# A change to a kernel

A Trainium2 kernel in raw Bass. Each change is traced through the code before it is run; then its result is given, and at the end why.

## The inputs

From the reference program:

~~~python
kernel_name = 'mk_decoder_postln_d1_seqx_r2_c735e5'
~~~

The reference program's inputs, by name, type and shape:

~~~text
x: float32 [16, 224, 512]
ctx_1024: float32 [16, 750, 512]
L0_attn_Wq: float32 [32, 32]
L0_attn_Wk: float32 [32, 32]
L0_attn_Wv: float32 [32, 32]
L0_attn_Wu: float32 [512, 512]
L0_attn_bu: float32 [512]
L0_xattn_Wq: float32 [512, 512]
L0_xattn_bq: float32 [512]
L0_xattn_Wk: float32 [512, 512]
L0_xattn_bk: float32 [512]
L0_xattn_Wv: float32 [512, 512]
L0_xattn_bv: float32 [512]
L0_ffn_wf: float32 [512, 512]
L0_ffn_uf: float32 [512, 512]
L0_ffn_bf: float32 [512]
L0_ffn_wi: float32 [512, 512]
L0_ffn_ui: float32 [512, 512]
L0_ffn_bi: float32 [512]
L0_ffn_wc: float32 [512, 512]
L0_ffn_uc: float32 [512, 512]
L0_ffn_bc: float32 [512]
L0_ffn_wo: float32 [512, 512]
L0_ffn_uo: float32 [512, 512]
L0_ffn_bo: float32 [512]
L0_ffn_in_c: float32 [512]
~~~

## The kernel

This version passes the check below. Parts that the changes do not touch are left out, as marked.

~~~python
from contextlib import ExitStack
from dataclasses import dataclass
import numpy as np
import concourse.bass as bass
from concourse import mybir
F32 = mybir.dt.float32
F32R = mybir.dt.float32r
BF16 = mybir.dt.bfloat16
U16 = mybir.dt.uint16
ALU = mybir.AluOpType
ACT = mybir.ActivationFunctionType
AX = mybir.AxisListType
B, T, D = 16, 224, 512
H, C = 16, 32
TC = 2
R = T // TC
KC = D // 128
# ... lines 18 to 20 left out
G = 4
# ... lines 22 to 24 left out
def wait(eng, sem, value):
    if not (isinstance(value, int) and value <= 0):
        eng.wait_ge(sem, value)
def within(n, end):
    return not isinstance(n, int) or 0 <= n < end
def load_weight(sp, buffer, landed, dram):
    sp.dma_start(buffer[:], dram.rearrange("(k p) e -> p k e", p=128)).then_inc(landed, 16)
def self_attention(nc, io, x1, raw, raw_in, shared, banks):
    with ExitStack() as ctx:
        def sb(name, shape, dt=F32):
            return ctx.enter_context(nc.sbuf_tensor("a_" + name, shape, dt))
        def sem(name):
            return ctx.enter_context(nc.semaphore("a_" + name))
        identity = shared.identity
        identity_b = sb("identity_b", [R, R], BF16)
        mask = sb("mask", [R, 2, R], BF16)
        wq4 = sb("wq4", [C, G, C])
        wk4 = sb("wk4", [C, G, C])
        a_diag = sb("a_diag", [128, 128])
        wv_diag = sb("wv_diag", [128, 128])
# ... lines 45 to 54 stand in the diff
        zs = sb("zs", [128, NG, T])
        nmax = sb("nmax", [R, 2, TC, G])
        rsum = sb("rsum", [R, 2, TC, G])
        rinv = sb("rinv", [R, 2, TC, G])
        p0, p1 = shared.p0, shared.p1
        pt0 = sb("pt0", [R, 2, G, T])
        pt1 = sb("pt1", [R, 2, G, R])
        yt_hi = sb("yt_hi", [128, 2, NG, T], F32R)
        yt_lo = sb("yt_lo", [128, 2, NG, T], F32R)
        r = sb("r", [R, TC, D])
        stats = sb("stats", [R, TC, 6])
        mv = sb("mv", [R, TC, 2])
        veps = sb("veps", [R, TC, 1])
        mhalf = shared.mhalf
        rstd = sb("rstd", [R, TC, 1])
        xn = sb("xn", [R, TC, D])
        ps_s, ps_t, ps_w, ps_z = banks[:, 0:G, :], banks[:, G:G + 2, :], banks[:, G + 2, :], banks[:, G + 3, :]
        bk_all = shared.bk_all
        ones = sb("ones", [128, R])
        bq = sb("bq", [128, KC, 1])
        bk = sb("bk", [128, KC, 1])
        const_ready = sem("const_ready")
        bias_in = sem("bias_in")
        spread = sem("spread")
        job_mm = sem("job_mm")
        job_round = sem("job_round")
        job_done = sem("job_done")
        wv_round = sem("wv_round")
        w_in = sem("w_in")
        wu_in = sem("wu_in")
        diag_in = sem("diag_in")
        bu_in = sem("bu_in")
# ... lines 87 to 93 stand in the diff
        z_done = sem("z_done")
        zc_done = sem("zc_done")
        s_done = sem("s_done")
        max_done = sem("max_done")
        exp_done = sem("exp_done")
        rinv_done = sem("rinv_done")
        norm_done = sem("norm_done")
        t_done = sem("t_done")
        ptd_done = sem("ptd_done")
        pta_done = sem("pta_done")
        pv_done = sem("pv_done")
        yh_done = sem("yh_done")
        yl_done = sem("yl_done")
        wu_done = sem("wu_done")
        r_done = shared.r_done
        stats_done = sem("stats_done")
        mv_done = sem("mv_done")
# ... lines 111 to 122 left out
        WU, KB, MP = 0, KC, KC + 1
        JOBS = MP + KC
        def sync(sp):
            def columns(b, odd):
# ... lines 127 to 129 left out
                sp.dma_start(xt[:, odd, :, :], io["xt"][b].rearrange("(g p) t -> p g t", p=128)).then_inc(xt_in[odd], 16)
            def rows(b, odd):
# ... lines 132 to 134 left out
                sp.dma_start(xrow[:, odd, :, :], io["x"][b].rearrange("(c p) d -> p c d", p=R)).then_inc(xrow_in[odd], 16)
            def residual_rows(b, odd):
                if not within(b, B):
                    return
                wait(sp, r_done, TC * (b - 1))
                sp.dma_start(xres[:, odd, :, :], io["x"][b].rearrange("(c p) d -> p c d", p=R)).then_inc(xres_in[odd], 16)
            def store(b):
                if not within(b, B):
                    return
                sp.wait_ge(xn_done, TC * (b + 1))
                sp.dma_start(x1[b].rearrange("(c p) d -> p c d", p=R), xn[:]).then_inc(stored, 16)
            def step(b, odd):
                columns(b + 1, 1 - odd)
                residual_rows(b - 1, 1 - odd)
                store(b - 3)
                rows(b + 1, 1 - odd)
            columns(0, 0)
            for j in range(G):
                sp.dma_start(wq4[:, j, :], io["wq"]).then_inc(w_in, 16)
                sp.dma_start(wk4[:, j, :], io["wk"]).then_inc(w_in, 16)
            load_weight(sp, wu_raw, wu_in, io["wu_t"])
# ... lines 156 to 164 stand in the diff
            rows(0, 0)
            load_weight(sp, raw[0], raw_in[0], io["xwq"])
            columns(1, 1)
            load_weight(sp, raw[1], raw_in[1], io["xwk"])
            rows(1, 1)
            load_weight(sp, raw[2], raw_in[2], io["xwv_t"])
            sp.dma_start(shared.bv_all[:], io["xbv"].rearrange("(a d) -> a d", a=1).to_broadcast((R, D))).then_inc(shared.bv_in, 16)
            for b in range(1, 4):
                step(b, b % 2)
            with sp.Fori(2, B // 2 - 1) as i:
                for odd in range(2):
                    step(2 * i + odd, odd)
            step(B - 2, B % 2)
            sp.dma_start(shared.ct_raw[:], io["ct"][0].rearrange("(k p) t -> p k t", p=128)).then_inc(shared.ct_in, 16)
            sp.dma_start(shared.cx_raw[:], io["cx"][0].rearrange("(c p) d -> p c d", p=XR)).then_inc(shared.cx_in, 16)
            sp.wait_ge(stored, 16 * (B - 5))
            sp.dma_start(shared.x1_raw[:], x1[0].rearrange("(c p) d -> p c d", p=R)).then_inc(shared.x1_in, 16)
            step(B - 1, (B - 1) % 2)
            step(B, B % 2)
            sp.wait_ge(s_done, G * STEPS)
            sp.wait_ge(stored, 16 * 2)
            sp.dma_start(shared.x1_odd[:], x1[1].rearrange("(c p) d -> p c d", p=R)).then_inc(shared.x1_odd_in, 16)
# ... lines 187 to 193 stand in the diff
                if not within(m, PAIRS):
                    return
                wait(pe, xt_in[odd], 16 * landed)
                wait(pe, yl_done, 2 * m - 4)
                wait(pe, zc_done, m)
                mm = pe.matmul(ps_z[:, 0:2 * T], a_diag[:], xt[:, odd, 2 * j:2 * j + 2, :], start=True, stop=True)
                if isinstance(m, int) and m in ZBIAS:
                    if m == ZBIAS[0]:
                        pe.wait_ge(bias_in, 32)
                        pe.wait_ge(raw_in[1], 16)
                        pe.wait_ge(spread, KC)
                        for k in range(KC):
                            pe.matmul(ps_z[0:R, QK:QK + 1], bk_all[:, k, :], bq[:, k, :], start=(k == 0), stop=(k == KC - 1))
                    for ck in ZBIAS_PART[m]:
                        for k in range(KC):
                            mm = pe.matmul(ps_z[:, ZB + ck:ZB + ck + 1], raw[1][:, k, 128 * ck:128 * ck + 128], bq[:, k, :],
                                           start=(k == 0), stop=(k == KC - 1))
                mm.then_inc(z_done, 1)
            def s(n, m, odd, g):
# ... lines 213 to 215 left out
                for h in range(G):
                    rows = slice(C * h, C * h + C)
                    wait(pe, exp_done, G * (n - 1) + h + 1)
                    pe.matmul(ps_s[0:R, h, 0:T], zs[rows, g, R:T], xt[rows, odd, g, :], start=True, stop=False, skip_group_check=True)
                for h in range(G):
                    rows = slice(C * h, C * h + C)
                    pe.matmul(ps_s[0:R, h, T:T + R], zs[rows, g, 0:R], xt[rows, odd, g, 0:R], start=False, stop=False,
                              skip_group_check=True)
                for h in range(G):
                    pe.matmul(ps_s[0:R, h, R:T + R], identity_b[:], mask[:, :, :], start=False, stop=True,
                              skip_group_check=True).then_inc(s_done, 1)
# ... lines 227 to 237 left out
                mm.then_inc(t_done, 1)
            def pv(n, g, odd, landed, m):
                if not within(n, STEPS):
                    return
                wait(pe, ptd_done, 2 * (n + 1))
                wait(pe, pta_done, n + 1)
                wait(pe, xrow_in[odd], 16 * landed)
                wait(pe, zc_done, min(m, PAIRS) if isinstance(m, int) else m)
                wait(pe, yl_done, n)
                for h in range(G):
                    pe.matmul(ps_z[C * h:C * h + C, 0:T], xrow[:, odd, 0, 128 * g + C * h:128 * g + C * h + C], pt0[:, g % 2, h, :],
                              start=True, stop=False, skip_group_check=True)
                for h in range(G):
                    mm = pe.matmul(ps_z[C * h:C * h + C, R:T], xrow[:, odd, 1, 128 * g + C * h:128 * g + C * h + C], pt1[:, g % 2, h, :],
                                   start=False, stop=True, skip_group_check=True)
                mm.then_inc(pv_done, 1)
            def wu(b, odd, c, first, last):
# ... lines 255 to 270 stand in the diff
                if piece == 0 and j > 0:
                    pe.wait_ge(job_done, j)
                if j < KB:
                    if j == 0:
                        pe.wait_ge(wu_in, 16)
                        pe.wait_ge(diag_in, 4 * 16)
                    pe.matmul(ps_w[:, :], wv_diag[:], wu_raw[:, j, :], start=True, stop=True).then_inc(job_mm, 1)
                    return
                if j == KB:
                    if piece == 0:
                        pe.wait_ge(raw_in[0], 16)
                        pe.wait_ge(spread, KC)
                    mm = pe.matmul(ps_w[0:R, :], bk_all[:, piece, :], raw[0][:, piece, :], start=(piece == 0), stop=(piece == KC - 1))
                else:
                    dk = j - MP
                    if dk == 0 and piece == 0:
                        pe.wait_ge(raw_in[1], 16)
                    mm = pe.matmul(ps_w[:, :], raw[0][:, piece, 128 * dk:128 * dk + 128], raw[1][:, piece, :],
# ... lines 289 to 314 left out
                        i += 1
                if ck == KC - 1:
                    mm.then_inc(shared.zt_done, 1)
            def late(n):
                if n == STEPS + 1:
                    first_turn()
                if n == STEPS + 3:
                    first_zt(0)
                    first_zt(1)
                if n == STEPS + 5:
                    first_zt(2)
                    first_zt(3)
            pe.wait_ge(prep_act, 1)
            z(0, 0, 0, 1)
            def steps(i, odd):
                b = 2 * i + odd
# ... lines 331 to 341 stand in the diff
                        late(n)
                    s(n, 2 * b + g // 2, odd, g)
                    w(0, 1)
                    pv(n - 3, (g - 3) % NG, *((odd, i + 1) if g == 3 else (1 - odd, i + odd)), 2 * b + (1, 2, 2, 3)[g])
                    w(1, 2)
                    t(n - 2, (g - 2) % NG, 1)
                    w(2, 3)
                    t(n - 2, (g - 2) % NG, 2)
                    w(3, 4)
                    if g == 0:
                        z(2 * b + 1, odd, 1, i + 1)
                    if g == 2:
                        z(2 * b + 2, 1 - odd, 0, i + odd + 1)
                    w(4, 5)
                    t(n - 1, (g - 1) % NG, 0)
                    w(5, 7)
            for b in range(4):
                steps(b // 2, b % 2)
            with pe.Fori(2, B // 2 - 1) as i:
                for odd in range(2):
                    steps(i, odd)
            for b in range(B - 2, B + 2):
# ... lines 364 to 370 stand in the diff
            a.then_inc(prep_act, 1)
            def exp(n, g, heads):
                if not within(n, STEPS):
                    return
                wait(act, t_done, 3 * (n - 3))
                for h in heads:
                    wait(act, max_done, G * n + h + 1)
                    for c in (1, 0):
                        src = ps_s[0:R, h, 0:T] if c else ps_s[0:R, h, T:T + R]
                        e = act.activation((p1 if c else p0)[:, g, h, :], src, ACT.Exp, bias=nmax[:, g % 2, c, h:h + 1],
                                           accum_out=rsum[:, g % 2, c, h:h + 1])
                    e.then_inc(exp_done, 1)
            def yh(n, g, b, odd):
                if not within(n, STEPS):
                    return
                if g == 0:
# ... lines 387 to 392 stand in the diff
                wait(act, pv_done, n - 1)
                wait(act, t_done, 3 * n + 3)
                act.activation(transposed(g, 2), unit_bank(g, 2), ACT.Copy).then_inc(pta_done, 1)
            def z_copy(m, j):
                if not within(m, PAIRS):
                    return
                wait(act, z_done, m + 1)
                wait(act, s_done, 2 * G * (m - 1))
                a = act.activation(zs[:, 2 * j:2 * j + 2, :], ps_z[:, 0:2 * T], ACT.Copy)
                if isinstance(m, int) and m in ZBIAS:
                    if m == ZBIAS[0]:
                        act.activation(shared.qk_bias[:], ps_z[0:R, QK:QK + 1], ACT.Copy)
                    ck = ZBIAS_PART[m][0]
# ... lines 406 to 414 stand in the diff
                act.activation(x_hi[:, 0:2, :], ps_s[:, 0, 0:2 * T].rearrange("p (k t) -> p k t", k=2), ACT.Copy)
                act.activation(x_hi[:, 2:4, :], ps_s[:, 1, 0:2 * T].rearrange("p (k t) -> p k t", k=2), ACT.Copy).then_inc(shared.x1th_done, 1)
                act.wait_ge(shared.ct_in, 16)
                act.wait_ge(t_done, 3 * STEPS)
                for k in range(KC):
                    act.activation(shared.ct_hi[:, k, 0:TX], shared.ct_raw[:, k, :], ACT.Copy).then_inc(shared.cth_done, 1)
            def first_z():
                z_hi, _ = shared.zt_first
                act.wait_ge(shared.zt_done, 1)
                for k in range(KC):
                    a = act.activation(z_hi[:, k, :], ps_s[:, 2 + k // 2, (k % 2) * T:(k % 2) * T + T], ACT.Identity,
                                       bias=shared.zbias[:, k:k + 1])
                a.then_inc(shared.zth_done, 1)
            def steps(b, odd):
# ... lines 429 to 434 stand in the diff
                    pt_copy(n - 2, (g - 2) % NG)
                    if isinstance(n, int) and n == STEPS + 1:
                        first_columns()
                    if g == 0:
                        z_copy(2 * b + 1, 1)
                    if g == 2:
                        z_copy(2 * b + 2, 0)
            for b in range(4):
                steps(b, b % 2)
            with act.Fori(2, B // 2 - 1) as i:
                for odd in range(2):
# ... lines 446 to 451 stand in the diff
                if not within(n, STEPS):
                    return
                for h in range(G):
                    wait(dve, s_done, G * n + h + 1)
                    dve.tensor_reduce(nmax[:, g % 2, 1, h:h + 1], ps_s[0:R, h, 0:T], AX.X, ALU.max, negate=True)
                    dve.tensor_reduce(nmax[:, g % 2, 0, h:h + 1], ps_s[0:R, h, T:T + R], AX.X, ALU.max, negate=True)\
                       .then_inc(max_done, 1)
            def inverse(n, g):
                if not within(n, STEPS):
                    return
                wait(dve, exp_done, G * (n + 1))
                wait(dve, norm_done, 2 * (n - 1))
                dve.reciprocal(rinv[:, g % 2, :, :], rsum[:, g % 2, :, :]).then_inc(rinv_done, 1)
            def pt_copy(n, g, unit):
                if not within(n, STEPS):
                    return
# ... lines 468 to 470 left out
            def yl(n, g, odd):
# ... lines 472 to 474 left out
                dve.tensor_tensor(yt_lo[:, odd, g, :], ps_z[:, 0:T], yt_hi[:, odd, g, :], ALU.subtract).then_inc(yl_done, 1)
            def residual(b, odd, c, landed):
# ... lines 477 to 481 left out
                dve.tensor_tensor(r[:, c, :], ps_w[0:R, :], xres[:, odd, c, :], ALU.add).then_inc(r_done, 1)
            def statistics(b):
                if not within(b, B):
                    return
                for c in range(TC):
                    wait(dve, r_done, TC * b + c + 1)
                    dve.bn_stats(stats[:, c, :], r[:, c, :]).then_inc(stats_done, 1)
                for c in range(TC):
                    dve.wait_ge(prep_act, 1)
                    wait(dve, stats_done, TC * b + c + 1)
                    dve.bn_aggr(mv[:, c, :], stats[:, c, :]).then_inc(mv_done, 1)
                wait(dve, mv_done, TC * (b + 1))
                dve.tensor_scalar(veps[:, :, 0], mv[:, :, 1], EPS, None, ALU.add).then_inc(veps_done, 1)
            def norm(b):
                if not within(b, B):
                    return
                wait(dve, rstd_done, b + 1)
                wait(dve, stored, 16 * b)
# ... lines 500 to 512 stand in the diff
                    dve.tensor_copy(shared.kbias[:], ps_w[0:R, :]).then_inc(job_done, 1)
                    return
                hi, lo = (w_hi[:, j, :], w_lo[:, j, :]) if j < KB else (shared.m_hi[:, j - MP, :], shared.m_lo[:, j - MP, :])
                dve.tensor_copy(hi, ps_w[:, :]).then_inc(job_round, 1)
                dve.wait_ge(job_round, j + 1 if j < KB else j)
                dve.tensor_tensor(lo, ps_w[:, :], hi, ALU.subtract).then_inc(job_done, 1)
            def early(n, middle):
                if middle and n in (0, 1):
                    job_out(WU + 2 * n)
                if not middle and n in (1, 2):
                    job_out(WU + 2 * n - 1)
                if not middle and 3 <= n <= 7:
                    job_out(KB + n - 3)
            def first_columns_low():
                x_hi, x_lo = shared.x1t_first
                dve.wait_ge(shared.x1th_done, 1)
                for k in (0, 2):
                    v = dve.tensor_tensor(x_lo[:, k:k + 2, :], ps_s[:, k // 2, 0:2 * T].rearrange("p (k t) -> p k t", k=2),
                                          x_hi[:, k:k + 2, :], ALU.subtract)
# ... lines 532 to 539 left out
            def first_z_low():
                z_hi, z_lo = shared.zt_first
                dve.wait_ge(shared.zth_done, 1)
                for k in range(KC):
                    v = dve.scalar_tensor_tensor(out=z_lo[:, k, :], in0=ps_s[:, 2 + k // 2, (k % 2) * T:(k % 2) * T + T],
                                                 scalar=shared.zbias[:, k:k + 1], in1=z_hi[:, k, :], op0=ALU.add, op1=ALU.subtract)
# ... lines 546 to 561 left out
                    smax(n, g)
                    yl(n - 3, (g - 3) % NG, y_odd)
                    if isinstance(n, int):
                        early(n, True)
                    pt_copy(n - 2, (g - 2) % NG, 1)
                    if g == 3:
                        statistics(b - 2)
                    if g == 0:
                        norm(b - 3)
                    pt_copy(n - 1, (g - 1) % NG, 0)
            for b in range(4):
                steps(b // 2, b % 2)
            with dve.Fori(2, B // 2 - 1) as i:
                for odd in range(2):
                    steps(i, odd)
            for b in range(B - 2, B + 2):
                steps(b // 2, b % 2)
# ... lines 579 to 603 stand in the diff
                    if k == 0:
                        pool.wait_ge(raw_in[2], 16)
                    pool.tensor_copy(shared.wv_hi[:, k, :], raw[2][:, k, :]).then_inc(wv_round, 1)
                    pool.wait_ge(wv_round, k + 1)
                    pool.tensor_tensor(shared.wv_lo[:, k, :], raw[2][:, k, :], shared.wv_hi[:, k, :], ALU.subtract)
            def normalise(n, g):
                if not within(n, STEPS):
                    return
                wait(pool, rinv_done, n + 1)
                for c, p, w in ((1, p1, T), (0, p0, R)):
                    inv = rinv[:, g % 2, c, :].rearrange("p (h a) -> p h a", a=1).to_broadcast((R, G, w))
                    pool.tensor_tensor(p[:, g, :, :], p[:, g, :, :], inv, ALU.mult).then_inc(norm_done, 1)
            def power(b):
                if not within(b, B):
                    return
                wait(pool, veps_done, b + 1)
                wait(pool, xn_done, TC * b)
# ... lines 621 to 632 left out
            def first_context_low():
# ... lines 634 to 636 left out
                for k in range(KC):
                    pool.wait_ge(shared.cth_done, k + 1)
                    pool.tensor_tensor(shared.ct_lo[:, k, 0:TX], shared.ct_raw[:, k, :], shared.ct_hi[:, k, 0:TX], ALU.subtract)\
# ... lines 640 to 648 left out
def cross_attention(nc, io, x1, x1_halves, x2, x2_halves, raw, raw_in, shared, opening, banks):
    with ExitStack() as ctx:
        def sb(name, shape, dt=F32):
            return ctx.enter_context(nc.sbuf_tensor("x_" + name, shape, dt))
        def sem(name):
            return ctx.enter_context(nc.semaphore("x_" + name))
# ... lines 655 to 719 left out
        r_done = opening.r_done
# ... lines 721 to 729 left out
        def sync(sp):
# ... lines 731 to 736 left out
            def loads(b, odd):
                wait(sp, ctl_done, KC * b)
                sp.dma_start(ct_raw[:], io["ct"][b].rearrange("(k p) t -> p k t", p=128)).then_inc(ct_in, 16)
# ... lines 740 to 750 left out
                sp.dma_start(cx_raw[:], io["cx"][b].rearrange("(c p) d -> p c d", p=XR)).then_inc(cx_in, 16)
# ... lines 752 to 765 left out
            for b in range(1, 4):
                loads(b, b % 2)
                if b == 2:
                    sp.wait_ge(s_done, TC)
                    for i, name in enumerate(("wf_t", "wi_t")):
                        load_weight(sp, raw[i], raw_in[i], io[name])
                    with nc.allow_non_contiguous_dma(reason="biases by partition"):
                        for j, n in enumerate("fic"):
                            sp.dma_start(opening.bias[:, j, :], io["b" + n].rearrange("(k p) -> p k", p=128)).then_inc(opening.b_in, 16)
                        sp.dma_start(opening.c0[:], io["in_c"].rearrange("(k p) -> p k", p=128)).then_inc(opening.b_in, 16)
# ... lines 776 to 782 left out
            load_weight(sp, raw[2], raw_in[2], io["wc_t"])
# ... lines 784 to 792 left out
        def tensor(pe):
# ... lines 794 to 810 left out
            def zt(b):
                wait(pe, x1tl_done, b + 1)
                wait(pe, r_done, TC * (b - 1))
                if isinstance(b, int) and b == 1:
                    pe.wait_ge(shared.r_done, TC * B)
# ... lines 816 to 904 left out
        def scalar(act):
            def x1th(b):
                if not (isinstance(b, int) and b == 1):
                    wait(act, x1t_in, 16 * (b - 1))
                    wait(act, zt_done, b)
                    act.activation(x1t_hi[:], x1t[:], ACT.Copy).then_inc(x1th_done, 1)
# ... lines 911 to 913 left out
                act.activation(x1t_hi[:, 0:2, :], ps_g[:, 0, 0:2 * T], ACT.Copy)
                act.activation(x1t_hi[:, 2:4, :], ps_g[:, 1, 0:2 * T], ACT.Copy).then_inc(x1th_done, 1)
            def cth(b):
                wait(act, ct_in, 16 * (b + 1))
                wait(act, s_done, TC * b)
                for k in range(KC):
                    act.activation(ct_hi[:, k, 0:TX], ct_raw[:, k, :], ACT.Copy).then_inc(cth_done, 1)
            def pth(b):
                wait(act, ot_done, 2 * b)
                for j in range(XC // 2):
                    wait(act, pt_done, XC // 2 * b + j + 1)
                    act.activation(pt_hi[:, 2 * j:2 * j + 2, :], ps_s[0:XR, j, 0:2 * T], ACT.Copy).then_inc(pth_done, 1)
# ... lines 926 to 931 left out
            def oth(b):
                wait(act, out_done, TC * b)
                for half in range(2):
                    wait(act, ot_done, 2 * b + half + 1)
                    act.activation(ot_hi[:, 2 * half:2 * half + 2, :], ps_g[:, half, 0:2 * T], ACT.Copy).then_inc(oth_done, 1)
            def cxh(b):
                wait(act, cx_in, 16 * (b + 1))
                wait(act, ot_done, 2 * b)
                for j in range(XC):
                    act.activation(cx_hi[:, j, :], cx_raw[:, j, :], ACT.Copy).then_inc(cxh_done, 1)
# ... lines 942 to 955 left out
            def separate_ahead(b):
                wait(act, ahead_in, 16 * (b - 1))
                wait(act, ahead_stored, 16 * (b - 2))
                act.activation(ahead_halves[:], ahead[:].bitcast(U16).rearrange("p c (d w) -> p c w d", w=2), ACT.Copy).then_inc(ahead_done, 1)
            def separate(b):
                wait(act, xn_done, TC * (b + 1))
                wait(act, halves_stored, 16 * b)
                act.activation(halves[:], xn[:].bitcast(U16).rearrange("p c (d w) -> p c w d", w=2), ACT.Copy).then_inc(halves_done, 1)
            def next_columns(b):
# ... lines 965 to 967 left out
                act.activation(opening.xt_hi[:, :, b, :], opening.x2t[b][:], ACT.Copy).then_inc(opening.xth_done, 1)
            def next_weight(i):
                act.wait_ge(raw_in[i], 16 * 2)
                act.wait_ge(s_done, TC * B)
                act.activation(opening.w[i][0][:], raw[i][:], ACT.Copy).then_inc(opening.act_rounded, 1)
# ... lines 973 to 1005 left out
        def vector(dve):
            def x1tl(b):
                wait(dve, x1th_done, b + 1)
                if not (isinstance(b, int) and b == 1):
                    dve.tensor_tensor(x1t_lo[:], x1t[:], x1t_hi[:], ALU.subtract).then_inc(x1tl_done, 1)
                    return
                dve.tensor_tensor(x1t_lo[:, 0:2, :], ps_g[:, 0, 0:2 * T], x1t_hi[:, 0:2, :], ALU.subtract)
                dve.tensor_tensor(x1t_lo[:, 2:4, :], ps_g[:, 1, 0:2 * T], x1t_hi[:, 2:4, :], ALU.subtract).then_inc(x1tl_done, 1)
# ... lines 1014 to 1021 left out
            def ptl(b):
                for j in range(XC // 2):
                    wait(dve, pth_done, XC // 2 * b + j + 1)
                    q = dve.tensor_tensor(pt_lo[:, 2 * j:2 * j + 2, :], ps_s[0:XR, j, 0:2 * T], pt_hi[:, 2 * j:2 * j + 2, :],
                                          ALU.subtract)
                q.then_inc(ptl_done, 1)
            def ztl(b):
                wait(dve, zth_done, b + 1)
                for k in range(KC):
                    q = dve.scalar_tensor_tensor(out=zt_lo[:, k, :], in0=pair(ps_h, k), scalar=zbias[:, k:k + 1],
                                                 in1=zt_hi[:, k, :], op0=ALU.add, op1=ALU.subtract)
                q.then_inc(ztl_done, 1)
            def otl(b):
                for half in range(2):
                    wait(dve, oth_done, 2 * b + half + 1)
                    q = dve.tensor_tensor(ot_lo[:, 2 * half:2 * half + 2, :], ps_g[:, half, 0:2 * T], ot_hi[:, 2 * half:2 * half + 2, :], ALU.subtract)
# ... lines 1038 to 1043 left out
            def residual(b, odd, rows=range(TC)):
                wait(dve, x1b_done, b + 1)
                for c in rows:
                    wait(dve, out_done, TC * b + c + 1)
                    dve.scalar_tensor_tensor(out=r[:, c, :], in0=ps_h[0:R, c, :], scalar=rinv[:, c:c + 1], in1=x1b[:, odd, c, :],
                                             op0=ALU.mult, op1=ALU.add).then_inc(r_done, 1)
            def statistics(b):
                for c in range(TC):
                    wait(dve, r_done, TC * b + c + 1)
# ... lines 1053 to 1059 left out
            def inverse(b):
                wait(dve, exp_done, TC * (b + 1))
                wait(dve, r_done, TC * b)
                dve.reciprocal(rinv[:], rsum[:]).then_inc(rinv_done, 1)
            def norm(b):
# ... lines 1065 to 1067 left out
                for c in range(TC):
                    dve.tensor_scalar(xn[:, c, :], r[:, c, :], mv[:, c, 0:1], rstd[:, c, :], ALU.subtract, ALU.mult)\
                       .then_inc(xn_done, 1)
            def next_columns_low(b):
                dve.wait_ge(opening.xth_done, b + 1)
                dve.tensor_tensor(opening.xt_lo[:, :, b, :], opening.x2t[b][:], opening.xt_hi[:, :, b, :], ALU.subtract)\
                   .then_inc(opening.xtl_done, 1)
            def next_weight_low(i):
                dve.wait_ge(opening.act_rounded, 1)
                dve.tensor_tensor(opening.w[i][1][:], raw[i][:], opening.w[i][0][:], ALU.subtract).then_inc(opening.w_split[i], 1)
# ... lines 1078 to 1120 left out
        def gpsimd(pool):
            pool.wait_ge(shared.xn_done, TC * B)
            pool.wait_ge(shared.bv_in, 16)
            def residual_bias(i, odd):
                b = 2 * i + odd
                wait(pool, x1_in[odd], 16 * (i + 1))
                wait(pool, r_done, TC * (b - 1))
                pool.tensor_tensor(x1b[:, odd, :, :], x1_raw[odd][:], bv_all[:, :].rearrange("p (a d) -> p a d", a=1).to_broadcast((R, TC, D)),
                                   ALU.add).then_inc(x1b_done, 1)
            def ctl(b):
                for k in range(KC):
                    wait(pool, cth_done, KC * b + k + 1)
                    pool.tensor_tensor(ct_lo[:, k, 0:TX], ct_raw[:, k, :], ct_hi[:, k, 0:TX], ALU.subtract).then_inc(ctl_done, 1)
            def cxl(b):
                for j in range(XC):
                    wait(pool, cxh_done, XC * b + j + 1)
                    pool.tensor_tensor(cx_lo[:, j, :], cx_raw[:, j, :], cx_hi[:, j, :], ALU.subtract).then_inc(cxl_done, 1)
# ... lines 1138 to 1141 left out
            def next_weight(i):
# ... lines 1143 to 1147 left out
                pool.tensor_tensor(lo[:], raw[i][:], hi[:], ALU.subtract).then_inc(opening.w_split[i], 1)
# ... lines 1149 to 1169 left out
def recurrence(nc, io, x2_halves, identity, cc, raw, raw_in, opening, closing, banks):
    GATES = ("f", "i", "c")
    HC = KC // 2
    TILES = 3 * KC
    with ExitStack() as ctx:
        def sb(name, shape, dt=F32):
            return ctx.enter_context(nc.sbuf_tensor("f_" + name, shape, dt))
        def sem(name):
            return ctx.enter_context(nc.semaphore("f_" + name))
# ... lines 1179 to 1181 left out
        plan = [(io[n + "_t"], *w[n]) for n in ("wf", "wi", "wc", "uf", "ui", "uc")] + [(io["wo_t"], *wf), (io["uo_t"], *wi)]
# ... lines 1183 to 1237 left out
        def gpsimd(pool):
# ... lines 1239 to 1241 left out
            def split(i):
# ... lines 1243 to 1246 left out
                pool.tensor_tensor(lo[:], raw[i % 3][:], hi[:], ALU.subtract).then_inc(w_split[i], 1)
# ... lines 1248 to 1250 left out
        def tensor(pe):
            def x_part(pair, half):
# ... lines 1253 to 1255 left out
                for j, n in enumerate(GATES):
                    for k2 in range(HC):
                        t = 6 * half + 2 * j + k2
                        m = slice(128 * (HC * half + k2), 128 * (HC * half + k2) + 128)
# ... lines 1260 to 1277 left out
            def c_tile(half, j, k2, ks):
                m = slice(128 * (HC * half + k2), 128 * (HC * half + k2) + 128)
                hi, lo = w["u" + GATES[j]]
                for k in ks:
                    pe.matmul(ps_gate[:, 2 * j + k2, 0:2 * T], hi[:, k, m], cc[:, k, :, :], start=(k == 0), stop=False, skip_group_check=True)
                for k in ks:
                    mm = pe.matmul(ps_gate[:, 2 * j + k2, 0:T], lo[:, k, m], cc[:, k, 0, :], start=False, stop=(k == KC - 1),
                                   skip_group_check=True)
# ... lines 1286 to 1296 left out
            def pair_steps(i):
                first, second = 2 * i, 2 * i + 1
                if not (isinstance(i, int) and i == 0):
                    wait(pe, cl_done, 2 * first)
                    c_gate(first, 0, 0)
                    c_gate(first, 0, 1)
                    c_gate(first, 0, 2)
                    if isinstance(i, int) and i == B // 2 - 1:
                        closing.turn(pe, 0)
                    for j in range(3):
                        c_gate(first, 1, j)
# ... lines 1308 to 1327 left out
            pe.wait_ge(opening.r_done, TC * B)
# ... lines 1329 to 1335 left out
        def scalar(act):
            def xth(b, a):
# ... lines 1338 to 1341 left out
                act.activation(xt_hi[:, :, a, :], x2t[:, a, :, :], ACT.Copy).then_inc(xth_done, 1)
# ... lines 1343 to 1356 left out
            def gate_tanh(b, half, j):
                cols = slice(HC * half, HC * half + HC)
                wait(act, add_done, 6 * (b - 1) + 3 * half + j + 1)
                act.activation(gate[:, j, cols, :], gate[:, j, cols, :], ACT.Tanh, scale=0.5 if j < 2 else 1.0).then_inc(act_done, 1)
            def opening_gates():
                act.wait_ge(u_done, 1)
                for j in range(3):
                    act.activation(u_bias[:, j, :], ps_gate[:, U_BANK, KC * j:KC * j + KC], ACT.Copy, scale=0.5 if j < 2 else 1.0)\
# ... lines 1365 to 1402 left out
            def last_weight(k):
                act.wait_ge(raw_in[7 % 3], 16 * 4)
                act.wait_ge(xpart_done, TILES * (B // 2) - 2)
                act.activation(plan[7][1][:, k, :], raw[7 % 3][:, k, :], ACT.Copy).then_inc(act_rounded, 1)
            def round_weight(i):
                act.wait_ge(raw_in[i % 3], 16 * (i // 3 + 2))
                act.activation(plan[i][1][:], raw[i % 3][:], ACT.Copy).then_inc(act_rounded, 1)
# ... lines 1410 to 1426 left out
        def vector(dve):
# ... lines 1428 to 1433 left out
            def xtl(b, a):
# ... lines 1435 to 1437 left out
                dve.tensor_tensor(xt_lo[:, :, a, :], x2t[:, a, :, :], xt_hi[:, :, a, :], ALU.subtract).then_inc(xtl_done, 1)
            def add(b, odd_pair, a, half, j):
                cols = slice(HC * half, HC * half + HC)
# ... lines 1441 to 1448 left out
            def cell(b, half):
                n = 2 * b + half
                cols = slice(HC * half, HC * half + HC)
# ... lines 1452 to 1461 left out
            def split(b, half):
                n = 2 * b + half
                cols = slice(HC * half, HC * half + HC)
# ... lines 1465 to 1468 left out
                dve.scalar_tensor_tensor(out=cc[:, cols, 1, :], in0=state[:, cols, :], scalar=0.5, in1=cc[:, cols, 0, :],
                                         op0=ALU.mult, op1=ALU.subtract).then_inc(cl_done, 1)
# ... lines 1471 to 1483 left out
            def last_weight_low(k):
                dve.wait_ge(act_rounded, 4 + k)
                dve.tensor_tensor(plan[7][2][:, k, :], raw[7 % 3][:, k, :], plan[7][1][:, k, :], ALU.subtract).then_inc(w_split[7], 1)
# ... lines 1487 to 1512 left out
            def split_weight(i):
                dve.wait_ge(act_rounded, ROUNDED[i])
                dve.tensor_tensor(plan[i][2][:], raw[i % 3][:], plan[i][1][:], ALU.subtract).then_inc(w_split[i], 1)
# ... lines 1516 to 1526 left out
def output_gate(nc, io, x2, out, identity, cc, banks, wo, uo, closing):
    P = 128
    TILES = B * T // P
# ... lines 1530 to 1534 left out
    with ExitStack() as ctx:
        def sb(name, shape, dt=F32):
            return ctx.enter_context(nc.sbuf_tensor("o_" + name, shape, dt))
        def sem(name):
            return ctx.enter_context(nc.semaphore("o_" + name))
        bo_all = closing.bo_all
        mhalf = closing.mhalf
        base = sb("base", [R, TC, D])
# ... lines 1543 to 1570 left out
        r_done = sem("r_done")
# ... lines 1572 to 1587 left out
        def sync(sp):
            def load(n):
                if n >= SLOTS:
                    sp.wait_ge(r_done, n - SLOTS + 1)
# ... lines 1592 to 1595 left out
            sp.dma_start(bo_all[:], io["bo"].rearrange("(a d) -> a d", a=1).to_broadcast((R, D))).then_inc(bo_in, 16)
# ... lines 1597 to 1603 left out
            for j in range(TURNS):
                for p, q, t, n in pieces(j):
                    sp.dma_start(turned[p:p + n, j, :], base[t:t + n, q, :]).then_inc(turned_in[j // 2], 16)
# ... lines 1607 to 1644 left out
        def xth(act, n):
# ... lines 1646 to 1650 left out
            act.activation(xt_hi[:, n % 2, :, :], turn_bank(n), ACT.Copy).then_inc(xth_done, 1)
        def xtl(dve, n):
# ... lines 1653 to 1655 left out
            dve.tensor_tensor(xt_lo[:, n % 2, :, :], turn_bank(n), xt_hi[:, n % 2, :, :], ALU.subtract).then_inc(xtl_done, 1)
# ... lines 1657 to 1675 left out
        def scalar(act):
            def tanh(n):
                act.wait_ge(pre_done, n + 1)
                if n >= 4:
                    act.wait_ge(r_done, n - 3)
# ... lines 1681 to 1687 left out
        def vector(dve):
# ... lines 1689 to 1696 left out
            def statistics(n):
# ... lines 1698 to 1700 left out
                dve.wait_ge(r_done, n + 1)
# ... lines 1702 to 1706 left out
            def norm(n):
# ... lines 1708 to 1713 left out
                dve.tensor_scalar(y[:, n % 4, :], r[:, s, :], mv[:, s, 0:1], rstd[:, s, :], ALU.subtract, ALU.mult).then_inc(y_done, 1)
# ... lines 1715 to 1717 left out
            dve.tensor_tensor(base[:], ps_b[0:R, :, :], bo_all[:, :].rearrange("p (a d) -> p a d", a=1).to_broadcast((R, TC, D)),
# ... lines 1719 to 1730 left out
            last = TILES - 1
            dve.tensor_tensor(r[:, last % 4, :], h[:, last % 4, :], x2_rows_of(last), ALU.add).then_inc(r_done, 1)
            statistics(last)
            norm(TILES - 2)
            norm(last)
        def gpsimd(pool):
            pool.wait_ge(closing.add_done, STATE_ADDS)
            def residual(n):
# ... lines 1739 to 1743 left out
                pool.tensor_tensor(r[:, n % 4, :], h[:, n % 4, :], x2_rows_of(n), ALU.add).then_inc(r_done, 1)
# ... lines 1745 to 1756 left out
class Shared:
# ... lines 1758 to 1802 left out
    r_done: object
    xn_done: object
@dataclass
class Opening:
# ... lines 1807 to 1819 left out
    r_done: object
# ... lines 1821 to 1849 left out
def decoder(nc, io, out):
    x1 = nc.dram_tensor("x1_scratch", (B, T, D), F32, kind="Internal").ap()
# ... lines 1852 to 1854 left out
    with ExitStack() as ctx:
        def sb(name, shape, dt=F32):
            return ctx.enter_context(nc.sbuf_tensor(name, shape, dt))
        def sem(name):
            return ctx.enter_context(nc.semaphore(name))
# ... lines 1860 to 1875 left out
        x1t_first, zt_first = (tuple(at(f"first{i}{part}", raw_at[i] - arena_at + part * 4 * KC * T, [128, KC, T]) for part in range(2))
# ... lines 1877 to 1879 left out
        opening = Opening(
# ... lines 1881 to 1883 left out
            r_done=sem("x_r_done"), xn_done=sem("x_xn_done"),
# ... lines 1885 to 1889 left out
        banks = ctx.enter_context(nc.psum_tensor("banks", [128, 8, 512], F32))
        with ExitStack() as ctx2:
# ... lines 1892 to 1898 left out
            shared = Shared(
# ... lines 1900 to 1909 left out
                **{n: sem("x1_" + n) for n in ("x1t_done", "x1th_done", "x1tl_done", "zt_done", "zth_done", "ztl_done", "cth_done",
                                               "ctl_done", "dot_done", "rowbias_done", "x1_odd_in", "r_done", "xn_done")})
            first = self_attention(nc, io, x1, raw, raw_in, shared, banks)
            second = cross_attention(nc, io, x1, x1_halves, x2, x2_halves, raw, raw_in, shared, opening, banks)
# ... lines 1914 to 1919 left out
        third = recurrence(nc, io, x2_halves, identity, cc, raw, raw_in, opening, closing, banks)
        fourth = output_gate(nc, io, x2, out, identity, cc, banks, opening.w[0], opening.w[1], closing)
        block = ctx.enter_context(nc.Block())
        @block.sync
        def _(sp):
            first.sync(sp)
# ... lines 1926 to 1929 left out
        def _(pe):
            first.tensor(pe)
# ... lines 1932 to 1935 left out
        def _(act):
            first.scalar(act)
# ... lines 1938 to 1941 left out
        def _(dve):
            first.vector(dve)
# ... lines 1944 to 1947 left out
        def _(pool):
            first.gpsimd(pool)
# ... lines 1950 to 1952 left out
def kernel(**inputs):
# ... lines 1954 to 1956 left out
    laid_out = {
# ... lines 1958 to 1965 left out
        "bu": a["L0_attn_bu"],
# ... lines 1967 to 1979 left out
    arrays, io = {}, {}
    for name, array in laid_out.items():
        arrays["in_" + name] = np.ascontiguousarray(array)
        io[name] = nc.dram_tensor("in_" + name, array.shape, F32, kind="ExternalInput").ap()
    out = nc.dram_tensor("out", (B, T, D), F32, kind="ExternalOutput").ap()
    decoder(nc, io, out)
    result = run_bass_kernel_spmd(nc, [arrays], core_ids=[0])
    return result.results[0]["out"]
~~~

## The check

Each version is built for the chip and then run in the instruction-level simulator with its race detector on. The run must end, and the outputs must be finite and agree with the reference within bounds. A version can fail by a data race, a semaphore race, a deadlock, NaN or inf, wrong values, a read of memory that it has not written, or a refusal by the build. The simulator fills memory that was never written with NaN and refuses most reads of bytes that still belong to an earlier tile. The race detector takes semaphore waits and drains, with what follows from them, as order. Queue order serves between TensorE's matmuls and transposes, except in the row-tile case below; on another engine it does not order a compute instruction's write after an earlier compute instruction's read, whatever the distance. It also counts as data races, when nothing orders them, two engines on one PSUM bank and 32-partition quadrant, reads included; two matmuls from different row tiles of one tiling mode into one bank and quadrant; and two Pool instructions in which different Q7 cores both read or both write the same 16 partitions, the cores being counted from each operand's start partition. A wait on an engine's compute instruction covers its earlier compute instructions. Most reads of SBUF or PSUM bytes last written under another tensor's name are refused, padding included.

## Change 1, to the kernel above

~~~diff
--- before.py
+++ after.py
@@ -45,10 +45,7 @@
         wu_raw = shared.wu_raw
         w_hi = sb("w_hi", [128, KC, D], F32R)
         w_lo = sb("w_lo", [128, KC, D], F32R)
-        bu_raw = sb("bu_raw", [128, D])
-        bu_split = sb("bu_split", [128, D], F32R)
-        two_rows = sb("two_rows", [128, R])
-        two_rows_r = sb("two_rows_r", [128, R], F32R)
+        bu_all = sb("bu_all", [R, D])
         xt = sb("xt", [128, 2, NG, T])
         xrow = sb("xrow", [R, 2, TC, D])
         xres = sb("xres", [R, 2, TC, D])
@@ -87,7 +84,7 @@
         prep_id = sem("prep_id")
         prep_mm = sem("prep_mm")
         prep_act = sem("prep_act")
-        prep_dve = sem("prep_dve")
+        opened = sem("opened")
         xt_in = [sem(f"xt_in{i}") for i in range(2)]
         xrow_in = [sem(f"xrow_in{i}") for i in range(2)]
         xres_in = [sem(f"xres_in{i}") for i in range(2)]
@@ -156,9 +153,7 @@
             sp.wait_ge(const_ready, 1)
             for g in range(G):
                 sp.dma_start(wv_diag[C * g:C * g + C, C * g:C * g + C], io["wv"]).then_inc(diag_in, 16)
-            sp.wait_ge(const_ready, 2)
-            for row in (0, 32):
-                sp.dma_start(bu_raw[row:row + 1, :], io["bu"].rearrange("(a d) -> a d", a=1)).then_inc(bu_in, 16)
+            sp.dma_start(bu_all[:], io["bu"].rearrange("(a d) -> a d", a=1).to_broadcast((R, D))).then_inc(bu_in, 16)
             with nc.allow_non_contiguous_dma(reason="biases by partition"):
                 sp.dma_start(bq[:], io["xbq"].rearrange("(k p a) -> p k a", p=128, a=1)).then_inc(bias_in, 16)
                 sp.dma_start(bk[:], io["xbk"].rearrange("(k p a) -> p k a", p=128, a=1)).then_inc(bias_in, 16)
@@ -187,7 +182,7 @@
             for b in range(B + 1, B + 3):
                 step(b, b % 2)
         def tensor(pe):
-            pe.wait_ge(const_ready, 8)
+            pe.wait_ge(const_ready, 6)
             pe.wait_ge(w_in, 2 * G * 16)
             pe.matmul(ps_z[:, 0:128], wq4[:, :, :], wk4[:, :, :], start=True, stop=True).then_inc(prep_mm, 1)
             def z(m, odd, j, landed):
@@ -255,16 +250,14 @@
                 if not within(b, B):
                     return
                 if first == 0:
-                    if isinstance(b, int) and b == 0 and c == 0:
-                        pe.wait_ge(job_done, JOBS)
-                        pe.wait_ge(prep_dve, 1)
                     wait(pe, yl_done, NG * (b + 1))
-                    wait(pe, r_done, TC * b + c)
-                products = [(two_rows_r[:], bu_split[:])]
+                    wait(pe, opened, TC * b + c + 1)
+                products = []
                 for y, w in ((yt_hi, w_hi), (yt_hi, w_lo), (yt_lo, w_hi)):
                     products += [(y[:, odd, k, c * R:c * R + R], w[:, k, :]) for k in range(KC)]
                 for i in range(first, last):
-                    mm = pe.matmul(ps_w[0:R, :], *products[i], start=(i == 0), stop=(i == len(products) - 1))
+                    mm = pe.matmul(ps_w[0:R, :], *products[i], start=False, stop=(i == len(products) - 1),
+                                   skip_group_check=True)
                 if last == len(products):
                     mm.then_inc(wu_done, 1)
             def job(j, piece):
@@ -331,11 +324,11 @@
                 for g in range(NG):
                     n = NG * b + g
                     projection = {3: (b - 1, 1 - odd, 0), 0: (b - 2, odd, 0), 1: (b - 2, odd, 1), 2: (b - 2, odd, 1)}[g]
-                    base = 7 if g % 2 == 0 else 0
+                    base, low = (6, 6) if g % 2 == 0 else (-1, 0)
                     def w(first, last):
                         if isinstance(n, int) and n < 2 * NG:
                             early(n, first)
-                        first, last = (min(base + i, 1 + 3 * KC) for i in (first, last))
+                        first, last = (min(max(base + i, low), low + 6) for i in (first, last))
                         if first < last:
                             wu(*projection, first, last)
                     if isinstance(n, int):
@@ -364,7 +357,7 @@
                 steps(b // 2, b % 2)
         def scalar(act):
             act.wait_ge(prep_mm, 1)
-            act.wait_ge(const_ready, 8)
+            act.wait_ge(const_ready, 6)
             for g in range(G):
                 own = slice(C * g, C * g + C)
                 a = act.activation(a_diag[own, own], ps_z[own, C * g:C * g + C], ACT.Copy, scale=float(D) ** -0.5)
@@ -387,6 +380,13 @@
                     wait(act, wu_done, TC * (b - 1))
                 wait(act, pv_done, n + 1)
                 act.activation(yt_hi[:, odd, g, :], ps_z[:, 0:T], ACT.Copy).then_inc(yh_done, 1)
+            def open_projection(b, c):
+                if not within(b, B):
+                    return
+                if isinstance(b, int) and b == 0 and c == 0:
+                    act.wait_ge(job_done, JOBS)
+                wait(act, r_done, TC * b + c)
+                act.activation(ps_w[0:R, :], bu_all[:], ACT.Copy).then_inc(opened, 1)
             def pt_copy(n, g):
                 if not within(n, STEPS):
                     return
@@ -406,9 +406,7 @@
                     a = act.activation(shared.zbias[:, ck:ck + 2], ps_z[:, ZB + ck:ZB + ck + 2], ACT.Copy)
                 a.then_inc(zc_done, 1)
             z_copy(0, 0)
-            act.activation(two_rows_r[:], two_rows[:], ACT.Copy).then_inc(prep_act, 1)
-            act.wait_ge(bu_in, 32)
-            act.activation(bu_split[:], bu_raw[:], ACT.Copy).then_inc(prep_act, 1)
+            act.wait_ge(bu_in, 16)
             def first_columns():
                 x_hi, _ = shared.x1t_first
                 act.wait_ge(shared.x1t_done, 1)
@@ -429,6 +427,8 @@
                 for g in range(NG):
                     n = NG * b + g
                     y_odd = odd if g == 3 else 1 - odd
+                    if g % 2 == 1:
+                        open_projection(*((b - 1, 0) if g == 3 else (b - 2, 1)))
                     exp(n, g, (0,))
                     yh(n - 3, (g - 3) % NG, b, y_odd)
                     exp(n, g, (1, 2, 3))
@@ -446,6 +446,7 @@
                     steps(2 * i + odd, odd)
             for b in range(B - 2, B + 1):
                 steps(b, b % 2)
+            open_projection(B - 1, 1)
             first_z()
         def vector(dve):
             def smax(n, g):
@@ -500,13 +501,10 @@
                 for c in range(TC):
                     dve.tensor_scalar(xn[:, c, :], r[:, c, :], mv[:, c, 0:1], rstd[:, c, :], ALU.subtract, ALU.mult)\
                        .then_inc(xn_done, 1)
-            dve.wait_ge(const_ready, 9)
+            dve.wait_ge(const_ready, 7)
             dve.wait_ge(bias_in, 32)
             for k in range(KC):
                 dve.tensor_scalar(bk_all[:, k, :], ones[:], bk[:, k, :], None, ALU.mult).then_inc(spread, 1)
-            dve.wait_ge(prep_act, 3)
-            low = slice(32, 33)
-            dve.tensor_tensor(bu_split[low, :], bu_raw[low, :], bu_split[low, :], ALU.subtract).then_inc(prep_dve, 1)
             def job_out(j):
                 dve.wait_ge(job_mm, j + 1)
                 if j == KB:
@@ -579,25 +577,19 @@
             norm(B - 1)
         def gpsimd(pool):
             pool.memset(wv_diag[:], 0.0).then_inc(const_ready, 1)
-            pool.memset(bu_raw[:], 0.0).then_inc(const_ready, 1)
             pool.memset(a_diag[:], 0.0).then_inc(const_ready, 1)
-            pool.memset(two_rows[:], 0.0).then_inc(const_ready, 1)
             pool.memset(identity[:], 1.0).then_inc(const_ready, 1)
             pool.memset(mask[:], 0.0).then_inc(const_ready, 1)
             pool.memset(mhalf[:], -0.5).then_inc(const_ready, 1)
-            pool.wait_ge(const_ready, 7)
+            pool.wait_ge(const_ready, 5)
             pool.affine_select(out=identity[:], in_=identity[:], compare_op=ALU.is_equal, fill=0.0, base=0,
                                pattern=[[-1, 128]], channel_multiplier=1).then_inc(prep_id, 1)
             pool.affine_select(out=mask[:], in_=mask[:], compare_op=ALU.is_ge, fill=NEG, base=0,
                                pattern=[[0, 2], [-1, R]], channel_multiplier=1).then_inc(prep_id, 1)
             pool.wait_ge(prep_id, 2)
-            pool.memset(two_rows[0:1, :], 1.0).then_inc(prep_id, 1)
-            pool.wait_ge(prep_id, 3)
-            pool.memset(two_rows[32:33, :], 1.0).then_inc(prep_id, 1)
-            pool.wait_ge(prep_id, 4)
             pool.tensor_copy(identity_b[:], identity[0:R, 0:R]).then_inc(const_ready, 1)
             pool.memset(ones[:], 1.0).then_inc(const_ready, 1)
-            pool.wait_ge(const_ready, 9)
+            pool.wait_ge(const_ready, 7)
             def early(n):
                 if 4 <= n < 4 + KC:
                     k = n - 4
~~~

### Trace

1. Hunks in order.
- SBUF: `bu_raw`, `bu_split`, `two_rows`, `two_rows_r` go, and `bu_all` `[R, D]` comes.
- Semaphores: `prep_dve` goes and `opened` comes.
- sync: the wait `const_ready` 2 and the two row DMAs become one broadcast DMA, `bu_in` +16.
- tensor: `const_ready` 8 becomes 6.
- `wu`: 13 products become 12, all with `start=False`, and it waits on `opened` in place of `job_done`, `prep_dve` and `r_done`. Bank 6 (`ps_w`).
- PE `steps`: new `base, low` ranges.
- scalar: `const_ready` 6; `open_projection` writes `ps_w`; the split of the bias goes and `bu_in` 16 is awaited; calls are added at odd g and one before `first_z()`.
- vector: `const_ready` 7, and the low-part subtraction is removed.
- gpsimd: four memsets go and the counts are renumbered.

2. Pool counts. The memsets of `wv_diag`, `a_diag`, `identity`, `mask` and `mhalf` give `const_ready` 1 to 5, and the wait is 5. `identity_b` gives 6 and `ones` gives 7. SP waits 1 before the `wv_diag` DMAs, and that memset is still first. PE and ACT wait 6, which covers `a_diag` and `identity_b`. DVE waits 7, which covers `ones`. `prep_id` reaches 2 and is waited for at 2. Each old `const_ready` threshold on Pool, PE, ACT and DVE falls by exactly the two memsets removed before it.

3. Removed waits. `prep_act` now reaches 1 only. The printed waits on it are `pe.wait_ge(prep_act, 1)` and `dve.wait_ge(prep_act, 1)`, and both are met. The 3-wait leaves with its subtraction, and `prep_dve` loses both its wait and its increment.

4. New operand. `bu_all` is filled by one DMA with `bu_in` +16. ACT executes `act.wait_ge(bu_in, 16)` before any `open_projection`. SP reaches that DMA after only `const_ready` 1 and earlier loads. The activation reads SBUF fp32 and writes fp32 `ps_w[0:R, :]`, one bank; the Trainium skill (PSUM page) allows ScalarE 4-byte writes there. SBUF use shrinks.

5. Does a matmul with `start=False` add to a bias that ACT wrote, or overwrite it? The Trainium skill's PSUM page says that ScalarE writes leave the written-bits alone, so an add needs them already set over 512 columns and partitions 0 to 111. The WU jobs run `pe.matmul(ps_w[:, :], ..., start=True, stop=True)`, and the last jobs (5 to 8) also write `ps_w[:, :]`, all columns and all four quadrants. A clearing first piece sets the bits of what it writes, and it writes the whole bank. From then on `wu` never clears. `z` and `pv` clear bank 7 (`ps_z`), scores clear banks 0 to 3, and `ps_t` is banks 4 and 5. `unit_bank` is left out; no printed line puts it on bank 6. So the bits stay set, and each group gives bias plus products. The page's warning that a seed must be 0 covers unknown bits; here the jobs make them known.

6. Product ranges. Odd g: `base, low = -1, 0`, so w(0,1) gives (0,0), nothing; w(1,2) gives (0,1); then (1,2), (2,3), (3,4); w(5,7) gives (4,6). Even g: `6, 6` gives (6,7), (7,8), (8,9), (9,10), (10,11), then (11, min(13,12)) = (11,12). All 12 are run once, and `last == len(products)` fires `wu_done` once, in even g.

7. Calls of `open_projection`. At g=3 it is (b-1, 0) for b = 1..16, so batches 0..15. At g=1 it is (b-2, 1) for b = 2..16, so batches 0..14. The tail call adds (15,1). The order is (0,0), (0,1), (1,0), ..., (15,1), 32 increments. PE waits `TC * b + c + 1`: 1 for the first, 9 for (4,0), 32 for (15,1). The loop values are the same expressions in `i`.

8. Bank races on `ps_w`. The first opening waits `job_done` 9, which follows DVE's last read of job 8 and, through `job_mm`, its matmuls. Later openings wait `r_done` `TC*b+c`, which is the DVE read of the previous group; the `residual` read follows `wu_done` by the flow of the passing code (its wait lines are left out). PE writes only after `opened`, and DVE reads after `wu_done`. ACT, PE and DVE take strict turns, so the dropped PE wait on `r_done` is implied.

9. Can the first opening deadlock? ACT meets it at n=7, before `exp(7, ...)`. Job 8 leaves DVE through `early(7, False)`: `3 <= n <= 7` gives KB+4 = 8. That call is not among the printed lines after `smax`, so it stands before it. On PE, the old code waited for `job_done` 9 inside w(0,1) of step 7, so job 8 is issued no later than the `early` at that spot. Before it stands `s(7)`, which needs `exp(6)`. No step-7 output of ACT is needed.

10. Middle trip, b=4. At g=1 ACT waits `r_done` 5 for (2,1). That is residual (2,0), whose `wu` ended on PE at g=0 with w(5,7). The old PE waited on the same count at w(0,1) of g=1, before t(n-2, 1), which DVE's later `pt_copy(n-2, ..., 1)` needs. So the residual must come before that copy, and as it is not printed after `smax`, it stands before it. It needs no `exp(n)`. At g=3, (3,0) waits `r_done` 6 with the same argument. This costs time only.

11. The turn at n=65. ACT's `first_columns` now follows open (14,1), which waits `r_done` 29. Could DVE sit in `first_columns_low` before residual (14,0)? In the old order ACT ran `pt_copy(63)` first, which needs t(63,2) on PE, behind the old w(0,1) with `r_done` 29. The residual therefore already preceded it, and that suspicion closes.

12. The tail. Open (15,1) waits `r_done` 31, given by residual (15,0) in DVE step 69, after PE finishes (15,0) at n=68. `first_z` comes next and needs `zt_done`, produced by `late(69)`. PE then needs `opened` 32 at w(1,2) of step 69. A cycle would need DVE to wait for `zth_done` in `first_z_low` before residual (15,0). The call site is left out. The zt matmuls only finish issuing at `late(69)`, so a wait placed after that residual is free; a printed cycle does not exist.

13. Overwriting `yt_hi`: `yh` at g==0 still waits `wu_done` `TC * (b - 1)`, and those groups still end at g=2. Adding the bias first in fp32 instead of as two rounded rows keeps the values close.

14. Weighing. No fault is shown. The riskiest new access is the ACT seed of `ps_w` followed by `start=False` products; it is closed by the full-bank `ps_w[:, :]` job matmuls that leave the bits set, and by `wait(pe, opened, TC * b + c + 1)`. What remains open is the unseen place of `first_z_low`. The forecast is a pass.

Verdict before the run: it passes the check (chance of passing: 85 in 100).

### Result

The version passed the check. It also gave the right result on a Trainium2 chip.

## Why change 1 passed

A near version deadlocked:

~~~text
DeadlockException: Deadlock detected!
simulate(): machine quiescent with 29 timeline(s) still parked — deadlock:
  core 0 I-11451: parked on SemWait { wait: SyncWait { sync_type: semaphore, id: 183, ant_name: Some("a_veps_done"), wait_mode: sem_ge_imm, wait_value: Some(16), wait_reg: None }, receive_overhead_ns: 8 }
  core 0 I-219: parked on SemWait { wait: SyncWait { sync_type: semaphore, id: 145, ant_name: Some("x1_xn_done"), wait_mode: sem_ge_imm, wait_value: Some(32), wait_reg: None }, receive_overhead_ns: 0 }
[cut]
~~~

From that version to this one:

~~~diff
--- before.py
+++ after.py
@@ -447,4 +447,5 @@
             for b in range(B - 2, B + 1):
                 steps(b, b % 2)
+            open_projection(B - 1, 1)
             first_z()
         def vector(dve):
~~~

The easiest place to break is the count of openings. PE waits `wait(pe, opened, TC * b + c + 1)`, which is 32 for the last group (15, 1). On ACT the loop ends with `range(B - 2, B + 1)`. Odd g there opens (b-1, 0) for batches 0 to 15 and (b-2, 1) for batches 0 to 14, 31 increments in all. The line `open_projection(B - 1, 1)` before `first_z()` adds the 32nd and writes the last bias into `ps_w`.

The near version lacks only that line. `opened` stays at 31, so PE stops before group (15, 1), and `r_done` never reaches 32. `statistics(15)` then cannot raise `veps_done` to 16. The message shows exactly this: a wait on `a_veps_done` for 16, which fits `power(15)`, and one on `x1_xn_done` for 32, which is `TC * B`. The PE wait on `opened` is likely among the 29 parked timelines, but the printed part does not name it.

The values hold because the jobs' `start=True` matmuls into all of `ps_w[:, :]` leave the written-bits set and no later printed matmul clears that bank. By the Trainium skill (PSUM page) ScalarE writes do not touch the bits, so `start=False` adds to the bias. The deciding count comes from the code.

The trace in hindsight. The forecast was right. Step 7 decided it: 16 + 15 + 1 = 32 openings against PE's last threshold of 32. Step 5 settled the seeded accumulation, and step 6 the split of the 12 products. Steps 8 to 12 leaned on left-out lines: the waits in `residual`, and where DVE calls `early(n, False)`, `residual` and `first_z_low`. The pass settles that none of these closes a cycle or races in the simulator, and the right result on the chip supports the seed surviving there.

To carry over. When a step that opens each accumulation group moves to another engine's queue, count its calls over that engine's own loop range, peeled ends included, against the consumer's last wait. Before seeding PSUM from ScalarE, find the matmul that leaves the written-bits set over the whole output.
